# A change to a kernel

A Trainium2 kernel in raw Bass. Each change is traced through the code before it is run; then its result is given, and at the end why.

## The inputs

From the reference program:

~~~python
kernel_name = 'mk_xattn_ffn_d2_seqx_r8_e1b8ba'
~~~

The reference program's inputs, by name, type and shape:

~~~text
x: float32 [8, 128, 128]
ctx_1024: float32 [8, 120, 128]
L0_xattn_Wq: float32 [128, 128]
L0_xattn_bq: float32 [128]
L0_xattn_Wk: float32 [128, 128]
L0_xattn_bk: float32 [128]
L0_xattn_Wv: float32 [128, 128]
L0_xattn_bv: float32 [128]
L0_xattn_Wo: float32 [128, 128]
L0_xattn_bo: float32 [128]
L0_ffn_w_gate: float32 [512, 128]
L0_ffn_w_up: float32 [512, 128]
L0_ffn_w_down: float32 [128, 512]
L1_xattn_Wq: float32 [128, 128]
L1_xattn_bq: float32 [128]
L1_xattn_Wk: float32 [128, 128]
L1_xattn_bk: float32 [128]
L1_xattn_Wv: float32 [128, 128]
L1_xattn_bv: float32 [128]
L1_xattn_Wo: float32 [128, 128]
L1_xattn_bo: float32 [128]
L1_ffn_W1: float32 [512, 128]
L1_ffn_b1: float32 [512]
L1_ffn_W2: float32 [128, 512]
L1_ffn_b2: float32 [128]
L1_ffn_scale: float32 []
~~~

## The kernel

This version passes the check below. Parts that the changes do not touch are left out, as marked.

~~~python
from contextlib import ExitStack
import numpy as np
import concourse.bass as bass
from concourse import mybir
ALU = mybir.AluOpType
ACT = mybir.ActivationFunctionType
AX = mybir.AxisListType
F32 = mybir.dt.float32
F16 = mybir.dt.float16
BF16 = mybir.dt.bfloat16
B, S, D = 8, 128, 128
KK = 120
H, HD = 16, 8
L = 2
R = 32
G = H * R // 128
PER = H // G
LG = L * G
VW = HD + 1
VP = 2 * VW
INNER = 512
NC = INNER // 128
SCALE = 1.0 / float(np.sqrt(HD))
EPS = 1e-5
BIAS16 = 0x4200
ROUND = 1.5 * 2.0 ** 23 + BIAS16
# ... lines 27 to 32 stand in the diff
KVO = 4
KP = 3 * R + PER
KF = 2
# ... lines 36 to 38 left out
NP = 8
# ... lines 40 to 49 stand in the diff
        def ps(name, shape, dt=F32):
            return ctx.enter_context(nc.psum_tensor(name, shape, dt))
        def sem(name):
# ... lines 53 to 81 stand in the diff
        vx = sb("vx", [KK, B, L * H, VP])
# ... lines 83 to 87 left out
        xnt = sb("xnt", [128, 2, 128])
        qf = sb("qf", [128, 2, D])
        qx = sb("qx", [128, QR, G, 4, PER * HD], F16)
        qs = sb("qs", [128, QS, G, 128], F16)
        mxn = sb("mxn", [128, 2, 128], F16)
# ... lines 93 to 129 left out
        psA = ps("psA", [128, 2, 512])
        psB = ps("psB", [128, 2, 512])
        psO = ps("psO", [128, 512])
        psTw = ps("psT", [128, 512])
        psT = psTw[:, 0:256].bitcast(F16)
# ... lines 135 to 147 stand in the diff
        d_k1 = [sem(f"d_k1_{c}") for c in range(B // K1S)]
        d_sh = [sem("d_sh0"), sem("d_sh1")]
        s_init, s_kzero0, s_kzero, s_bqs, s_ozero = (sem(n) for n in (
            "s_init", "s_kzero0", "s_kzero", "s_bqs", "s_ozero"))
        s_mzero = sem("s_mzero")
# ... lines 153 to 155 left out
        s_tx, s_xnt, s_q, s_qf, s_qhi, s_qx = (sem(n) for n in (
            "s_tx", "s_xnt", "s_q", "s_qf", "s_qhi", "s_qx"))
        s_qta, s_qsa, s_a, s_max, s_tm, s_sh = (sem(n) for n in (
            "s_qta", "s_qsa", "s_a", "s_max", "s_tm", "s_sh"))
# ... lines 160 to 171 left out
        s_xh, s_xl, s_od, s_eb, s_w1e, s_w2e, s_hp, s_ht, s_y1 = (sem(n) for n in (
            "s_xh", "s_xl", "s_od", "s_eb", "s_w1e", "s_w2e", "s_hp", "s_ht", "s_y1"))
        s_fzero = sem("s_fzero")
        MAIN = range(1, 11)
        SECOND = range(11, 17)
        LAST = range(17, L * B + 13)
        def at(step, j, *args, n=L * B):
            if 0 <= j < n:
                step(j, *args)
# ... lines 181 to 199 stand in the diff
                sp.dma_start(hsel[:, :], half_sel).then_inc(d_b1, 16)
            def send_even(b):
                sp.wait_ge(s_xl, b + 1)
# ... lines 203 to 212 left out
            def send_kf(b, i0, i1):
                sp.wait_ge(s_kzero0, 1)
                sp.wait_ge(s_kfl, G * (b + 1))
                sp.wait_ge(s_kfh, G * (b + 1))
                for i in range(i0, i1):
                    sp.dma_start(kbd[i:3 * R:PER, i, :, b, :], kf[i:3 * R:PER, b, :, :]).then_inc(d_kf[b], 16)
# ... lines 219 to 228 left out
            def send_k1(c, part):
# ... lines 230 to 236 left out
                for i in range(PER):
                    sp.dma_start(kbd[part * R + i:part * R + R:PER, i, :, b0:b1, :],
                                 (kl if part == 1 else kh)[R * i:R * (i + 1), 1, b0 * KK:b1 * KK]).then_inc(d_k1[c], 16)
            def send_shift(j):
                sp.wait_ge(s_sh, j + 1)
# ... lines 242 to 253 stand in the diff
            send_k0(1, 0, 0, 4)
            send_shift(2)
# ... lines 256 to 301 left out
        def _(pool):
# ... lines 303 to 306 left out
            def zero_vx():
                pool.memset(vx[:, :, :, VP - 1:VP].rearrange("p b h r -> p (b h) r"), 1.0).then_inc(s_vz, 1)
                pool.memset(vx[:, :, :, 0:VW].rearrange("p b h r -> p (b h) r"), 0.0).then_inc(s_vz, 1)
                pool.memset(ones[:, :], 1.0).then_inc(s_vz, 1)
            def zero_kbd(c):
                b0, b1 = K0[c]
# ... lines 313 to 328 stand in the diff
                pool.tensor_copy(qx[:, j % QR, :, 0:2, :],
                                 q.unsqueeze(2).to_broadcast([128, G, 2, PER * HD])).then_inc(s_qhi, 1)
            def rstd(k):
                pool.wait_ge(s_ve, k + 1)
                if k == 0:
                    pool.wait_ge(s_init, 1)
                if RS <= k < L * B + RS:
                    pool.wait_ge(s_qf, k - RS + 1)
                elif k >= L * B + RS:
                    pool.wait_ge(s_xn, k - L * B - RS + 1)
                pool.tensor_tensor(rs[:, k % RS:k % RS + 1], ve[:, k % 2:k % 2 + 1], mhalf[:, :],
                                   ALU.pow).then_inc(s_rs, 1)
# ... lines 341 to 362 left out
            def add_bias(k):
# ... lines 364 to 369 left out
                col = (BI_O, BI_O + D, BI_2)[k // B]
# ... lines 371 to 378 stand in the diff
                add_bias(2 * B + b)
# ... lines 380 to 387 left out
            def part_odd(b):
# ... lines 389 to 392 left out
                if b >= 2:
# ... lines 394 to 411 stand in the diff
            rstd(4)
            add_bias(0)
            hi_q(3)
# ... lines 415 to 494 left out
            for t in LAST:
                at(hi_xn, t - 16, n=B)
                at(add_bias1, t - 15, n=B)
                at(rstd1, t - 15, n=B)
# ... lines 499 to 518 stand in the diff
                act.wait_ge(s_wr, 1)
                act.wait_ge(s_init, 4)
                for w in range(3):
# ... lines 522 to 548 stand in the diff
                act.wait_ge(s_kfl, G * (b + 1))
                act.wait_ge(s_kfh, G * (b + 1))
                for i in range(i0, i1):
                    act.dma_start(kbd[i:3 * R:PER, i, :, b, :], kf[i:3 * R:PER, b, :, :]).then_inc(d_kf[b], 16)
            def send_k0(c, part, i0, i1):
# ... lines 554 to 558 left out
                    act.wait_ge(s_kh, c + 1)
# ... lines 560 to 568 stand in the diff
                    act.wait_ge(s_vz, 3)
                act.copy(vx[:, b, :, VW:VW + HD], psO[0:KK, 0:256].rearrange("p (h d) -> p h d", d=HD)).then_inc(s_vx, 1)
            def copy_qsa(j):
                act.wait_ge(s_qta, j + 1)
                if j >= QS:
                    act.wait_ge(s_b, G * (j - QS + 1))
                act.copy(qs[:, j % QS, :, :], psT[:, :].rearrange("p (g s) -> p g s", g=G)).then_inc(s_qsa, 1)
            def exp(j, g):
                u = G * j + g
                act.wait_ge(s_b, u + 1)
                if u >= PR:
                    act.wait_ge(s_pv, u - PR + 1)
                act.activation(pt[:, u % PR, :], psB[0:KK, u % 2, :], ACT.Exp).then_inc(s_exp, 1)
# ... lines 582 to 633 left out
            def send_odd(b):
                act.wait_ge(s_xl, b + 1)
                act.wait_ge(s_xh, 2 * (b + 1))
# ... lines 637 to 675 stand in the diff
            copy_ot(0)
            copy_qsa(3)
            exp(1, 2)
            exp(1, 3)
            for t in MAIN:
# ... lines 681 to 687 stand in the diff
# ... lines 688 to 694 left out
                at(exp, t + 1, 3)
            for t in SECOND:
# ... lines 697 to 703 stand in the diff
                at(copy_ot, t)
                at(exp, t + 1, 1)
                at(exp, t + 1, 2)
# ... lines 707 to 712 left out
        def _(dve):
# ... lines 714 to 720 stand in the diff
                if k < B:
                    dve.wait_ge(d_x0 if b < 2 else d_x1, 16)
                else:
                    dve.wait_ge(s_x2 if k < 2 * B else s_x3, b + 1)
                dve.bn_stats(st[:, k % 2, :], x[:, b, :]).then_inc(s_st, 1)
                dve.wait_ge(s_st, k + 1)
                if k >= 2 * B + 2:
                    dve.wait_ge(s_xn, k - 2 * B - 1)
                dve.bn_aggr(mv[:, k % 2, :], st[:, k % 2, :]).then_inc(s_mv, 1)
                dve.wait_ge(s_mv, k + 1)
                if k >= 2:
                    dve.wait_ge(s_rs, k - 1)
                dve.tensor_scalar(ve[:, k % 2:k % 2 + 1], mv[:, k % 2, 1:2], EPS, None, ALU.add).then_inc(s_ve, 1)
# ... lines 734 to 746 left out
            def lo_k(ly, c):
# ... lines 748 to 750 left out
                dve.scalar_tensor_tensor(out=kl[:, ly, b0 * KK:b1 * KK], in0=psK[:, 0:(b1 - b0) * KK],
                                         scalar=kb[:, ly:ly + 1], in1=kh[:, ly, b0 * KK:b1 * KK],
                                         op0=ALU.add, op1=ALU.subtract).then_inc(s_kl, 1)
            def lo_k1(c):
# ... lines 755 to 768 stand in the diff
                dve.wait_ge(d_bias, 16)
                dve.tensor_tensor(bias[:, BI_O:BI_O + L * D], psO[:, 0:L * D], bias[:, BI_O:BI_O + L * D],
# ... lines 771 to 782 stand in the diff
            def row_max(j, g):
                u = G * j + g
                dve.wait_ge(s_a, u + 1)
                if j >= 2 and g == 0:
                    dve.wait_ge(s_tm, j - 1)
                dve.tensor_reduce(mxn[:, j % 2, g:H:G],
                                  psA[:, u % 2, 0:PER * KK].rearrange("p (i k) -> p i k", i=PER),
# ... lines 790 to 797 stand in the diff
# ... lines 798 to 910 left out
            def outer_weights(b):
# ... lines 912 to 914 left out
                dve.scalar_tensor_tensor(out=w2e[:, b % 2, :, :],
# ... lines 916 to 918 left out
                                         op0=ALU.mult, op1=ALU.add).then_inc(s_w2e, 1)
            def stats1(b):
                stats(2 * B + b)
# ... lines 922 to 928 stand in the diff
                                  rs[:, (L * B + b) % RS:(L * B + b) % RS + 1], ALU.subtract, ALU.mult).then_inc(s_xn, 1)
            def norm_ffn(b):
# ... lines 931 to 933 left out
                dve.tensor_scalar(xr[:, b % 2, :], x[:, b, :], fmv[:, b % 2, 0:1], frs[:, b % 2:b % 2 + 1],
# ... lines 935 to 977 stand in the diff
# ... lines 978 to 1020 left out
        def _(pe):
            read = {"psA0": None, "psA1": None, "psO": (s_ozero, 1), "psT": None, "psK": None, "psX": None}
            def take(bank, reader, count):
                if read[bank]:
                    pe.wait_ge(*read[bank])
                read[bank] = (reader, count)
            def project_k(ly, c):
# ... lines 1028 to 1035 left out
                pe.matmul(psK[:, 0:(b1 - b0) * KK], watt[:, ly * D:(ly + 1) * D], ctxt[:, b0 * KK:b1 * KK],
                          start=True, stop=True).then_inc(s_k, 1)
            def project_k1(c):
# ... lines 1039 to 1091 stand in the diff
                take("psO", s_bo, 1)
                for ly in range(L):
                    mm = pe.matmul(psO[:, ly * D:(ly + 1) * D], bvb[:, ly, :],
# ... lines 1095 to 1101 stand in the diff
                for g in range(G):
                    mm = pe.transpose(psT[:, g * 128:(g + 1) * 128],
                                      qx[:, j % QR, g, :, :].rearrange("p c n -> p (c n)"),
                                      i16[:, :])
                mm.then_inc(s_qta, 1)
# ... lines 1107 to 1122 stand in the diff
                                pe.wait_ge(d_k0[c], 16 * 3 * PER)
# ... lines 1124 to 1134 stand in the diff
                              maska[:, :].unsqueeze(1).to_broadcast([128, PER, KK]), start=True, stop=False)
                pe.matmul(psA[:, u % 2, 0:PER * KK], qs[0:KP, j % QS, g, :], kbd[:, :, g, b, :],
                          start=ly == 1, stop=True).then_inc(s_a, 1)
            def pass_b(j, g):
# ... lines 1139 to 1151 stand in the diff
                              skip_group_check=True)
                for i in range(PER):
                    mm = pe.matmul(psB[0:KK, u % 2, i * 128:(i + 1) * 128],
                                   kbd[:, i, g, b, :], qs[0:KP, j % QS, g, :],
                                   start=ly == 1, stop=True, skip_group_check=ly == 0)
                mm.then_inc(s_b, 1)
# ... lines 1158 to 1218 left out
            def pair_weights(b):
# ... lines 1220 to 1223 left out
                take(banks[1][0], s_w2e, b + 1)
                pe.matmul(banks[0][1], od[:, b % 2, 0, :], ev[:, b % 2, :], start=True, stop=True)
# ... lines 1226 to 1232 stand in the diff
                else:
                    pe.wait_ge(s_ht, NC * (b - 1))
                for c in range(NC):
                    mm = pe.matmul(psB[:, b % 2, c * 128:(c + 1) * 128], w1e[:, b % 2, c * 128:(c + 1) * 128],
                                   xnt[:, k % 2, :], start=True, stop=True)
                mm.then_inc(s_hp, 1)
            def outer(b):
                pe.wait_ge(s_w2e, b + 1)
                take("psX", s_x4, b + 1)
                for c in range(NC):
                    pe.wait_ge(s_ht, NC * b + c + 1)
                    mm = pe.matmul(psX[:, :], ht[:, b % 2, c, :], w2e[:, b % 2, c, :],
                                   start=c == 0, stop=c == NC - 1)
# ... lines 1246 to 1294 stand in the diff
            values(0, 3)
            pass_a(2, 1)
            for t in MAIN:
# ... lines 1298 to 1315 left out
                at(values, t, 1)
# ... lines 1317 to 1323 stand in the diff
                at(turn_qa, t + 2)
# ... lines 1325 to 1340 left out
                at(values, t, 2)
# ... lines 1342 to 1348 stand in the diff
                at(outer, t - 17, n=B)
                at(turn_xn1, t - 14, n=B)
def kernel(**inputs):
# ... lines 1352 to 1361 left out
    mask = _np.where(keys > rows, -1e30, 0.0).astype(_ml.bfloat16)[ORDER]
    eye = _np.eye(128, dtype=_np.float32)
    paired = _np.arange(D).reshape(G // 2, 2, PER, HD).transpose(0, 2, 1, 3).reshape(D)
# ... lines 1365 to 1388 stand in the diff
    arrays, args = {}, []
# ... lines 1390 to 1392 left out
        args.append(nc.dram_tensor(name, v.shape, _mybir.dt.from_np(v.dtype), kind="ExternalInput").ap())
# ... lines 1394 to 1397 left out
~~~

## The check

Each version is built for the chip and then run in the instruction-level simulator with its race detector on. The run must end, and the outputs must be finite and agree with the reference within bounds. A version can fail by a data race, a semaphore race, a deadlock, NaN or inf, wrong values, a read of memory that it has not written, or a refusal by the build. The simulator fills memory that was never written with NaN and refuses most reads of bytes that still belong to an earlier tile.

## Change 1, to the kernel above

~~~diff
--- before.py
+++ after.py
@@ -27,6 +27,7 @@
 TINY = 1e-5
 QMAX = 127.0
 QR = 2
+QV = 1
 QS = 4
 RS = 4
 PR = 6
@@ -40,10 +41,14 @@
 PAIRS = [(a, half) for a in range(NC) for half in range(2)]
 ORDER = [1 + 2 * a + 2 * NC * half for a, half in PAIRS] + [2 + 2 * a + 2 * NC * half for a, half in PAIRS]
 ORDER += [t for t in range(S) if t not in ORDER]
-W_KV, W_Q, W_O = 0, 512, 768
-BI_Q, BI_O, BI_2, BI_S = 0, 256, 512, 640
-BI_N = 641
-def build(nc, x_in, ctx_t, w_kf, w_att, w_ffn0, w_ffn1, bias_row, b1_col, id32, mask_a, mask_b, bias_k, bias_v, k_one, half_sel, out):
+W_Q, W_O = 512, 640
+BI_Q, BI_O, BI_2, BI_S = 0, 128, 384, 512
+BI_N = 513
+KI_B, KI_C = D, D + 6
+QI_W, QI_B, QI_X = D, 2 * D, 3 * D
+CI_A, CI_M, CI_V, CI_S = 0, KK // 2, KK // 2 + 64, KK // 2 + 66
+CI_N = CI_S + PER
+def build(nc, x_in, k_in, q_in, c_in, w_att, w_ffn0, w_ffn1, bias_row, b1_col, k_one, half_sel, out):
     with ExitStack() as ctx:
         def sb(name, shape, dt=F32):
             return ctx.enter_context(nc.sbuf_tensor(name, shape, dt))
@@ -53,29 +58,29 @@
             return ctx.enter_context(nc.semaphore(name))
         x = sb("x", [128, B, D])
         xb = sb("xb", [128, B, D])
-        ctxt = sb("ctxt", [128, B * KK])
-        watt = sb("watt", [128, 1024])
+        ki = sb("ki", [128, KI_C + B * KK])
+        wkf, kb, ctxt = ki[:, 0:D].rearrange("p (g n) -> p g n", g=G), ki[:, KI_B:KI_C], ki[:, KI_C:KI_C + B * KK]
+        qi = sb("qi", [128, QI_X + B * S])
+        i32, wq0, bq0, xt = qi[:, 0:D], qi[:, QI_W:QI_B], qi[:, QI_B:QI_X], qi[:, QI_X:QI_X + B * S]
+        ci = sb("ci", [128, CI_N])
+        maska, maskb = ci[:, CI_A:CI_M].bitcast(BF16), ci[0:KK, CI_M:CI_V].bitcast(BF16)
+        bvc, sel = ci[:, CI_V:CI_S], ci[0:KP, CI_S:CI_N]
+        watt = sb("watt", [128, 896])
         wf0 = sb("wf0", [128, 3, INNER])
         wf1 = sb("wf1", [128, 2, INNER])
         bias = sb("bias", [128, BI_N])
         b1c = sb("b1c", [128, NC])
-        i32 = sb("i32", [128, 128])
         i16 = sb("i16", [128, 128], F16)
         ibf = sb("ibf", [128, 128], BF16)
-        maska = sb("maska", [128, KK], BF16)
-        maskb = sb("maskb", [KK, 128], BF16)
         ones = sb("ones", [128, 128])
         mhalf = sb("mhalf", [128, 1])
         magic = sb("magic", [128, 1])
         nmagic = sb("nmagic", [128, 1])
         bqs = sb("bqs", [128, L * D])
         cen = sb("cen", [128, 128])
-        wkf = sb("wkf", [128, G, 3 * R])
         wqc = sb("wqc", [128, L * D])
-        bvc = sb("bvc", [128, L])
         bvb = sb("bvb", [128, L, D])
-        kb = sb("kb", [128, L + G])
-        kf = sb("kf", [3 * R, KF, G, KK], F16)
+        kf = sb("kf", [KP, KF, G, KK], F16)
         kh = sb("kh", [128, L, B * KK], F16)
         kl = sb("kl", [128, L, B * KK], F16)
         kbd = sb("kbd", [KP, PER, G, B, KK], F16)
@@ -135,13 +140,14 @@
         psK = ps("psK", [128, 512])
         psX = ps("psX", [128, 128])
         warm = sb("warm", [128, INNER], BF16)
-        d_x0, d_x1, d_ctx0, d_ctx1, d_wkf, d_wkv, d_wq, d_wo, d_bq, d_bias, d_i32, d_maska, d_maskb, d_kb, d_bvc = (
-            sem(n) for n in ("d_x0", "d_x1", "d_ctx0", "d_ctx1", "d_wkf", "d_wkv", "d_wq", "d_wo", "d_bq", "d_bias",
-                             "d_i32", "d_maska", "d_maskb", "d_kb", "d_bvc"))
+        scr = sb("scr", [128, 1])
+        d_x0, d_x1, d_xt0, d_xt1, d_ki, d_ctx1, d_qi, d_ci, d_wkv, d_wo, d_bias = (sem(n) for n in (
+            "d_x0", "d_x1", "d_xt0", "d_xt1", "d_ki", "d_ctx1", "d_qi", "d_ci", "d_wkv", "d_wo", "d_bias"))
+        s_qv, s_qvh, s_kxd, s_kxa, s_kxp, s_kone = (sem(n) for n in ("s_qv", "s_qvh", "s_kxd", "s_kxa", "s_kxp", "s_kone"))
         s_warm, s_vz, s_cen, s_cq, s_wqc, s_id, s_bvb, s_vb, s_bo = (sem(n) for n in (
             "s_warm", "s_vz", "s_cen", "s_cq", "s_wqc", "s_id", "s_bvb", "s_vb", "s_bo"))
         d_wf0, d_wf1, d_b1, d_out = sem("d_wf0"), sem("d_wf1"), sem("d_b1"), sem("d_out")
-        d_kone0, d_kone1 = sem("d_kone0"), sem("d_kone1")
+        d_kone = sem("d_kone")
         d_kf = [sem(f"d_kf{b}") for b in range(KF)]
         s_kf, s_kfh, s_kfl = (sem(n) for n in ("s_kf", "s_kfh", "s_kfl"))
         d_k0 = [sem(f"d_k0_{c}") for c in range(len(K0))]
@@ -181,19 +187,16 @@
         block = ctx.enter_context(nc.Block())
         @block.sync
         def _(sp):
-            xv = x_in.rearrange("b s d -> s b d")
-            def ones_of(b0, b1):
-                return k_one[:, :, b0 * KK:b1 * KK]
-            sp.dma_start(ctxt[:, 0:KF * KK], ctx_t[:, 0:KF * KK]).then_inc(d_ctx0, 16)
-            sp.dma_start(x[:, 0:2, :], xv[:, 0:2, :]).then_inc(d_x0, 16)
-            sp.dma_start(watt[:, W_Q:W_O], w_att[:, W_Q:W_O]).then_inc(d_wq, 16)
-            sp.dma_start(maska[:, :], mask_a).then_inc(d_maska, 16)
-            sp.dma_start(kbd[3 * R:KP, :, :, 0:KF, :].rearrange("p i g b k -> p (i g) (b k)"), ones_of(0, KF)).then_inc(d_kone0, 16)
-            sp.dma_start(ctxt[:, KF * KK:B * KK], ctx_t[:, KF * KK:B * KK]).then_inc(d_ctx1, 16)
+            sp.dma_start(ki[:, 0:KI_C + KK], k_in[:, 0:KI_C + KK]).then_inc(d_ki, 16)
+            sp.dma_start(x[:, 0:2, :].rearrange("p b d -> p (b d)"), x_in[:, 0:2 * D]).then_inc(d_x0, 16)
+            sp.dma_start(ci[:, :], c_in).then_inc(d_ci, 16)
+            sp.dma_start(ki[:, KI_C + KK:KI_C + B * KK], k_in[:, KI_C + KK:KI_C + B * KK]).then_inc(d_ctx1, 16)
             def load_x():
-                sp.dma_start(x[:, 2:B, :], xv[:, 2:B, :]).then_inc(d_x1, 16)
+                sp.dma_start(x[:, 2:B, :].rearrange("p b d -> p (b d)"), x_in[:, 2 * D:B * D]).then_inc(d_x1, 16)
+            def load_ones():
+                sp.dma_start(kbd[3 * R:KP, :, :, 1:B, :].rearrange("p i g b k -> p (i g) (b k)"), k_one).then_inc(d_kone, 16)
             def load_wo():
-                sp.dma_start(watt[:, W_O:1024], w_att[:, W_O:1024]).then_inc(d_wo, 16)
+                sp.dma_start(watt[:, W_Q:896], w_att[:, W_Q:896]).then_inc(d_wo, 16)
             def load_ffn1():
                 sp.dma_start(wf1[:, :, :], w_ffn1.rearrange("p (a n) -> p a n", a=2)).then_inc(d_wf1, 16)
                 sp.dma_start(b1c[:, :], b1_col).then_inc(d_b1, 16)
@@ -242,12 +245,11 @@
                 if j >= QS:
                     sp.wait_ge(s_qsa, j + 1)
                 sp.dma_start(qs[3 * R:KP, j % QS, :, :], sht[:, j % 2, :]).then_inc(d_sh[j % 2], 16)
+            load_ones()
             load_x()
-            send_kf(0, 0, 2)
+            send_kf(1, 0, 2)
+            load_wo()
             send_k0(0, 0, 0, 4)
-            load_wo()
-            send_kf(1, 0, 2)
-            send_shift(0)
             send_k0(0, 2, 0, 4)
             send_k0(0, 1, 0, 4)
             send_shift(1)
@@ -313,16 +315,14 @@
                 pool.memset(kbd[0:3 * R, :, :, b0:b1, :].rearrange("p i g b k -> p (i g) (b k)").bitcast(F32),
                             0.0).then_inc(s_kzero, 1)
             def center():
-                pool.wait_ge(d_i32, 16)
+                pool.wait_ge(d_qi, 16)
                 pool.tensor_scalar(cen[:, :], i32[:, :], 1.0 / D, None, ALU.subtract).then_inc(s_cen, 1)
             def identities():
-                pool.wait_ge(d_i32, 16)
+                pool.wait_ge(d_qi, 16)
                 pool.tensor_copy(i16[:, :], i32[:, :]).then_inc(s_id, 1)
                 pool.tensor_copy(ibf[:, :], i32[:, :]).then_inc(s_id, 1)
             def hi_q(j):
                 pool.wait_ge(s_qf, j + 1)
-                if j == 0:
-                    pool.wait_ge(s_init, 4)
                 if j >= QR:
                     pool.wait_ge(s_qta, j - QR + 1)
                 q = qf[:, j % 2, :].rearrange("p (g n) -> p g n", g=G)
@@ -371,8 +371,14 @@
                 pool.tensor_tensor(xb[:, b, :], x[:, b, :], bias[:, col:col + D], ALU.add).then_inc(s_xb, 1)
             def split_q(j):
                 q = qf[:, j % 2, :].rearrange("p (g n) -> p g n", g=G)
-                pool.wait_ge(s_qhi, j + 1)
+                pool.wait_ge(s_qhi, j - QV + 1)
                 pool.tensor_tensor(qx[:, j % QR, :, 2, :], q, qx[:, j % QR, :, 0, :], ALU.subtract).then_inc(s_qx, 1)
+            def spread_kp(g):
+                pool.wait_ge(d_ci, 16)
+                pool.wait_ge(s_kone, 1)
+                pool.wait_ge(s_kfl, g + 1)
+                pool.tensor_tensor(kbd[:, :, g, 0, :], kf[:, 0, g, :].unsqueeze(1).to_broadcast([KP, PER, KK]),
+                                   sel[:, :].unsqueeze(2).to_broadcast([KP, PER, KK]), ALU.mult).then_inc(s_kxp, 1)
             def rstd1(b):
                 rstd(2 * B + b)
             def add_bias1(b):
@@ -394,18 +400,17 @@
                     pool.wait_ge(s_eb, b - 1)
                 pool.tensor_tensor(od[0:3 * NP, b % 2, :, :], oa[:, b % 2, :].unsqueeze(1).to_broadcast([3 * NP, 2, D]),
                                    hsel[:, :].unsqueeze(2).to_broadcast([3 * NP, 2, D]), ALU.mult).then_inc(s_od, 1)
-            zero_vx()
             center()
             rstd(0)
+            identities()
+            zero_vx()
+            rstd(1)
+            spread_kp(3)
+            hi_q(1)
+            split_q(1)
             zero_kbd(0)
-            identities()
-            hi_q(0)
-            split_q(0)
-            rstd(1)
             rstd(2)
-            hi_q(1)
             rstd(3)
-            split_q(1)
             hi_q(2)
             split_q(2)
             zero_kbd(1)
@@ -499,20 +504,23 @@
                 at(part_odd, t - 17, n=B)
         @block.scalar
         def _(act):
-            act.dma_start(wkf[:, :, :], w_kf).then_inc(d_wkf, 16)
-            act.dma_start(i32[:, :], id32).then_inc(d_i32, 16)
-            act.dma_start(kb[:, :], bias_k).then_inc(d_kb, 16)
-            act.dma_start(bias[:, BI_Q:BI_O], bias_row[:, BI_Q:BI_O].to_broadcast([128, BI_O - BI_Q])).then_inc(d_bq, 16)
+            act.dma_start(qi[:, 0:QI_B], q_in[:, 0:QI_B]).then_inc(d_qi, 16)
+            act.dma_start(qi[:, QI_B:QI_X + 2 * S], q_in[:, QI_B:QI_X + 2 * S]).then_inc(d_xt0, 16)
+            act.wait_ge(s_init, 1)
+            act.activation(scr[:, :], mhalf[:, :], ACT.Exp)
             def load_wv():
                 act.dma_start(watt[:, 0:W_Q], w_att[:, 0:W_Q]).then_inc(d_wkv, 16)
-            def load_late():
-                act.dma_start(maskb[:, :], mask_b).then_inc(d_maskb, 16)
-                act.dma_start(bvc[:, :], bias_v).then_inc(d_bvc, 16)
+            def load_xt():
+                act.dma_start(qi[:, QI_X + 2 * S:QI_X + B * S], q_in[:, QI_X + 2 * S:QI_X + B * S]).then_inc(d_xt1, 16)
             def load_bias():
-                act.dma_start(bias[:, BI_O:BI_N], bias_row[:, BI_O:BI_N].to_broadcast([128, BI_N - BI_O])).then_inc(
-                    d_bias, 16)
-            def load_ones():
-                act.dma_start(kbd[3 * R:KP, :, :, KF:B, :].rearrange("p i g b k -> p (i g) (b k)"), k_one[:, :, KF * KK:B * KK]).then_inc(d_kone1, 16)
+                act.dma_start(bias[:, :], bias_row).then_inc(d_bias, 16)
+            def spread_ka(g):
+                act.wait_ge(s_kone, 1)
+                act.wait_ge(d_ci, 16)
+                act.wait_ge(s_kfl, g + 1)
+                for i in range(PER):
+                    mm = act.activation(kbd[:, i, g, 0, :], kf[:, 0, g, :], ACT.Copy, scale=sel[:, i:i + 1])
+                mm.then_inc(s_kxa, 1)
             def load_ffn0():
                 act.dma_start(wf0[:, :, :], w_ffn0.rearrange("p (a n) -> p a n", a=3)).then_inc(d_wf0, 16)
             def scale_weights():
@@ -522,27 +530,25 @@
                     act.activation(wtmp[:, w, :], wf0[:, w, :], ACT.Identity, bias=magic[:, :],
                                    scale=wrec[:, w:w + 1]).then_inc(s_wt, 1)
             def copy_xnt(k):
-                act.wait_ge(s_tx, k + 1)
-                if k >= 2:
+                act.wait_ge(s_tx, k - B + 1)
+                if k >= B + 2:
                     act.wait_ge(s_q, min(k - 1, L * B))
                 if k >= 2 * B + 2:
                     act.wait_ge(s_hp, k - 2 * B - 1)
                 act.copy(xnt[:, k % 2, :], psX[:, :] if k < 2 * B else psT[:, 0:256].bitcast(F32)).then_inc(s_xnt, 1)
+            def copy_x1(b):
+                copy_xnt(B + b)
             def hi_k(ly, c):
                 b0, b1 = (K0, K1)[ly][c]
                 n = ly * len(K0) + c
                 act.wait_ge(s_k, n + 1)
-                if n == 0:
-                    act.wait_ge(d_kb, 16)
                 act.activation(kh[:, ly, b0 * KK:b1 * KK], psK[:, 0:(b1 - b0) * KK], ACT.Identity,
                                bias=kb[:, ly:ly + 1], scale=1.0).then_inc(s_kh, 1)
             def hi_k1(c):
                 hi_k(1, c)
             def hi_kf(b, g):
                 act.wait_ge(s_kf, G * b + g + 1)
-                if b == 0 and g == 0:
-                    act.wait_ge(d_kb, 16)
-                act.activation(kf[:, b, g, :], (psA, psB)[g // 2][0:3 * R, g % 2, 0:KK], ACT.Identity,
+                act.activation(kf[0:3 * R, b, g, :], psB[0:3 * R, b, g * KK:(g + 1) * KK], ACT.Identity,
                                bias=kb[0:3 * R, L + g:L + g + 1], scale=1.0).then_inc(s_kfh, 1)
             def send_kf(b, i0, i1):
                 act.wait_ge(s_kzero0, 1)
@@ -560,9 +566,12 @@
                 for i in range(i0, i1):
                     act.dma_start(kbd[part * R + i:part * R + R:PER, i, :, b0:b1, :],
                                   (kl if part == 1 else kh)[R * i:R * (i + 1), 0, b0 * KK:b1 * KK]).then_inc(d_k0[c], 16)
-            def center_copy():
-                act.wait_ge(s_cq, 1)
-                act.activation(wqc[:, :], psO[:, 0:L * D], ACT.Copy, scale=SCALE).then_inc(s_wqc, 1)
+            def center_copy(ly):
+                act.wait_ge(s_cq, ly + 1)
+                act.activation(wqc[:, ly * D:(ly + 1) * D], psO[:, ly * D:(ly + 1) * D], ACT.Copy, scale=SCALE).then_inc(s_wqc, 1)
+            def shift_first():
+                act.wait_ge(s_tm, 1)
+                act.copy(qs[3 * R:KP, 0, :, :], psT[3 * R:KP, :].rearrange("p (g s) -> p g s", g=G)).then_inc(s_sh, 1)
             def copy_v(b):
                 act.wait_ge(s_v, b + 1)
                 if b == 0:
@@ -637,39 +646,35 @@
                 if b >= 2:
                     act.wait_ge(s_od, b - 1)
                 act.dma_start(oa[:, b % 2, :], xhl[NP:2 * NP, b % 2, 1:4, :]).then_inc(d_oa[b % 2], 16)
+            hi_kf(0, 0)
+            hi_kf(0, 1)
+            center_copy(0)
             load_wv()
-            load_ffn0()
-            load_late()
-            hi_kf(0, 0)
-            copy_xnt(0)
-            center_copy()
-            hi_kf(0, 1)
             hi_kf(0, 2)
             hi_kf(0, 3)
+            spread_ka(1)
+            load_xt()
+            copy_qsa(0)
             hi_kf(1, 0)
-            send_kf(0, 2, 4)
-            copy_xnt(1)
-            hi_k(0, 0)
             hi_kf(1, 1)
-            copy_qsa(0)
-            load_ones()
-            copy_v(0)
             hi_kf(1, 2)
             hi_kf(1, 3)
-            copy_xnt(2)
+            load_bias()
             send_kf(1, 2, 4)
+            copy_qsa(1)
+            copy_v(0)
+            shift_first()
+            hi_k(0, 0)
+            load_ffn0()
+            exp(0, 0)
+            exp(0, 1)
+            copy_qsa(2)
+            center_copy(1)
             copy_v(1)
-            copy_qsa(1)
-            copy_xnt(3)
-            load_bias()
-            exp(0, 0)
-            copy_qsa(2)
+            exp(0, 2)
+            exp(0, 3)
+            hi_k(0, 1)
             scale_weights()
-            exp(0, 1)
-            exp(0, 2)
-            copy_xnt(4)
-            hi_k(0, 1)
-            exp(0, 3)
             copy_ov(0)
             exp(1, 0)
             exp(1, 1)
@@ -681,7 +686,7 @@
                 at(copy_up, t - 2, n=B)
                 at(hi_k1, t - 2, n=2)
                 at(copy_ov, t)
-                at(copy_xnt, t + 4)
+                at(copy_x1, t - 4, n=B)
                 at(copy_v, t + 1, n=B)
                 at(exp, t + 1, 0)
                 at(copy_qsa, t + 3)
@@ -697,7 +702,7 @@
                 at(copy_xnt1, t - 15, n=B)
                 at(copy_ov, t)
                 at(send_odd, t - 13, n=B)
-                at(copy_xnt, t + 4)
+                at(copy_x1, t - 4, n=B)
                 at(copy_qsa, t + 3)
                 at(exp, t + 1, 0)
                 at(gelu, t - 16, n=B)
@@ -714,7 +719,8 @@
             dve.memset(warm[:, :], 1.0).then_inc(s_warm, 1)
             dve.memset(psO[:, :], 0.0).then_inc(s_ozero, 1)
             dve.memset(mxn[:, :, :].rearrange("p a n -> p (a n)").bitcast(F32), 0.0).then_inc(s_mzero, 1)
-            dve.memset(kbd[0:3 * R, :, :, 0:KF, :].rearrange("p i g b k -> p (i g) (b k)").bitcast(F32),
+            dve.memset(kf[3 * R:KP, 0, :, :], 1.0).then_inc(s_kone, 1)
+            dve.memset(kbd[0:3 * R, :, :, 1:KF, :].rearrange("p i g b k -> p (i g) (b k)").bitcast(F32),
                        0.0).then_inc(s_kzero0, 1)
             def stats(k):
                 b = k % B
@@ -755,14 +761,31 @@
                 lo_k(1, c)
             def lo_kf(b, g):
                 dve.wait_ge(s_kfh, G * b + g + 1)
-                dve.scalar_tensor_tensor(out=kf[R:2 * R, b, g, :], in0=(psA, psB)[g // 2][R:2 * R, g % 2, 0:KK],
+                dve.scalar_tensor_tensor(out=kf[R:2 * R, b, g, :], in0=psB[R:2 * R, b, g * KK:(g + 1) * KK],
                                          scalar=kb[R:2 * R, L + g:L + g + 1], in1=kf[R:2 * R, b, g, :],
                                          op0=ALU.add, op1=ALU.subtract).then_inc(s_kfl, 1)
-            def scale_bq():
-                dve.wait_ge(d_bq, 16)
-                dve.tensor_scalar(bqs[:, :], bias[:, BI_Q:BI_Q + L * D], SCALE, None, ALU.mult).then_inc(s_bqs, 1)
+            def scale_bq(ly):
+                dve.wait_ge(*((d_xt0, 16), (d_bias, 16))[ly])
+                dve.tensor_scalar(bqs[:, ly * D:(ly + 1) * D], (bq0[:, :], bias[:, BI_Q:BI_Q + D])[ly], SCALE, None,
+                                  ALU.mult).then_inc(s_bqs, 1)
+            def spread_kd(g):
+                dve.wait_ge(d_ci, 16)
+                dve.wait_ge(s_kone, 1)
+                dve.wait_ge(s_kfl, g + 1)
+                dve.tensor_tensor(kbd[:, :, g, 0, :], kf[:, 0, g, :].unsqueeze(1).to_broadcast([KP, PER, KK]),
+                                  sel[:, :].unsqueeze(2).to_broadcast([KP, PER, KK]), ALU.mult).then_inc(s_kxd, 1)
+            def hi_qv(j):
+                dve.wait_ge(s_qf, j + 1)
+                dve.wait_ge(s_init, 4)
+                q = qf[:, j % 2, :].rearrange("p (g n) -> p g n", g=G)
+                dve.tensor_copy(qx[:, j % QR, :, 0:2, :],
+                                q.unsqueeze(2).to_broadcast([128, G, 2, PER * HD])).then_inc(s_qvh, 1)
+            def split_qv(j):
+                q = qf[:, j % 2, :].rearrange("p (g n) -> p g n", g=G)
+                dve.wait_ge(s_qvh, j + 1)
+                dve.tensor_tensor(qx[:, j % QR, :, 2, :], q, qx[:, j % QR, :, 0, :], ALU.subtract).then_inc(s_qv, 1)
             def spread_bv():
-                dve.wait_ge(d_bvc, 16)
+                dve.wait_ge(d_ci, 16)
                 dve.tensor_copy(bvb[:, :, :], bvc[:, :].unsqueeze(2).to_broadcast([128, L, D])).then_inc(s_bvb, 1)
             def output_bias():
                 dve.wait_ge(s_vb, 1)
@@ -771,12 +794,14 @@
                                   ALU.add).then_inc(s_bo, 1)
             def scale_q(j):
                 ly = j // B
-                if j == 0:
-                    dve.wait_ge(s_bqs, 1)
+                if j % B == 0:
+                    dve.wait_ge(s_bqs, ly + 1)
                 dve.wait_ge(s_q, j + 1)
                 dve.wait_ge(s_rs, j + 1)
-                if j >= 2:
-                    dve.wait_ge(s_qx, j - 1)
+                if 2 <= j < QV + 2:
+                    dve.wait_ge(s_qv, j - 1)
+                elif j >= 2:
+                    dve.wait_ge(s_qx, j - 1 - QV)
                 dve.scalar_tensor_tensor(out=qf[:, j % 2, :], in0=psX[:, :], scalar=rs[:, j % RS:j % RS + 1],
                                          in1=bqs[:, ly * D:(ly + 1) * D], op0=ALU.mult,
                                          op1=ALU.add).then_inc(s_qf, 1)
@@ -790,8 +815,8 @@
                                   AX.X, ALU.max, negate=True).then_inc(s_max, 1)
             def copy_shift(j):
                 dve.wait_ge(s_tm, j + 1)
-                if j >= 2:
-                    dve.wait_ge(d_sh[j % 2], 16 * (j // 2))
+                if j >= 3:
+                    dve.wait_ge(d_sh[j % 2], 16 * ((j - 1) // 2))
                 dve.tensor_copy(sht[:, j % 2, :], psT[0:H, 0:128]).then_inc(s_sh, 1)
             def divide(j):
                 o = psK[:, 0:256].rearrange("p (n v) -> p n v", v=R)
@@ -922,7 +947,7 @@
             def norm1(b):
                 dve.wait_ge(s_rs, L * B + b + 1)
                 if b >= 2:
-                    dve.wait_ge(s_tx, L * B + b - 1)
+                    dve.wait_ge(s_tx, B + b - 1)
                     dve.wait_ge(s_xl, b - 1)
                     dve.wait_ge(s_xh, 2 * (b - 1))
                 dve.tensor_scalar(xn[:, b % 2, :], x[:, b, :], mv[:, b % 2, 0:1],
@@ -935,43 +960,47 @@
                                   ALU.subtract, ALU.mult).then_inc(s_xr, 1)
             def residual1(b):
                 residual(2 * B + b)
+            lo_kf(0, 0)
             stats(0)
-            stats(1)
-            scale_bq()
-            lo_kf(0, 0)
             lo_kf(0, 1)
+            spread_kd(0)
+            scale_bq(0)
             lo_kf(0, 2)
+            spread_kd(2)
             lo_kf(0, 3)
             scale_q(0)
+            hi_qv(0)
+            split_qv(0)
+            stats(1)
             lo_kf(1, 0)
-            stats(2)
-            spread_bv()
+            lo_kf(1, 1)
+            lo_kf(1, 2)
+            lo_kf(1, 3)
+            row_max(0, 0)
+            row_max(0, 1)
             scale_q(1)
-            lo_kf(1, 1)
-            stats(3)
-            row_max(0, 0)
-            lo_kf(1, 2)
-            row_max(0, 1)
-            lo_kf(1, 3)
             row_max(0, 2)
             row_max(0, 3)
+            stats(2)
             lo_k(0, 0)
-            copy_shift(0)
             scale_q(2)
+            stats(3)
+            row_max(1, 0)
+            row_max(1, 1)
+            spread_bv()
+            row_max(1, 2)
+            row_max(1, 3)
+            copy_shift(1)
             weight_means()
             stats(4)
             weight_scales()
-            row_max(1, 0)
-            row_max(1, 1)
             output_bias()
-            row_max(1, 2)
-            row_max(1, 3)
             stats(5)
-            copy_shift(1)
             scale_q(3)
             clip_weights()
             lo_k(0, 1)
             row_max(2, 0)
+            scale_bq(1)
             for t in MAIN:
                 at(lo_k1, t - 3, n=2)
                 at(x_step, t - 2, n=B)
@@ -1039,53 +1068,60 @@
                 project_k(1, c)
             def project_kf(b, g):
                 if b == 0 and g == 0:
-                    pe.wait_ge(d_ctx0, 16)
-                    pe.wait_ge(d_wkf, 16)
-                if g < 2:
-                    take(f"psA{g}", s_kfl, G * b + g + 1)
-                elif b > 0:
-                    pe.wait_ge(s_kfl, G * (b - 1) + g + 1)
-                pe.matmul((psA, psB)[g // 2][0:3 * R, g % 2, 0:KK], wkf[:, g, :], ctxt[:, b * KK:(b + 1) * KK],
-                          start=True, stop=True).then_inc(s_kf, 1)
+                    pe.wait_ge(d_ki, 16)
+                if b == 1 and g == 0:
+                    pe.wait_ge(d_ctx1, 16)
+                for c in range(3):
+                    mm = pe.matmul(psB[R * c:R * c + R, b, g * KK:(g + 1) * KK], wkf[:, g, :], ctxt[:, b * KK:(b + 1) * KK],
+                                   start=True, stop=True)
+                mm.then_inc(s_kf, 1)
             def project_v(b):
                 if b == 0:
                     pe.wait_ge(d_wkv, 16)
-                    pe.wait_ge(d_ctx0, 16)
-                if b == KF:
+                    pe.wait_ge(d_ki, 16)
+                if b == 1:
                     pe.wait_ge(d_ctx1, 16)
                 take("psO", s_vx, b + 1)
                 pe.matmul(psO[0:KK, 0:256], ctxt[:, b * KK:(b + 1) * KK], watt[:, 2 * D:4 * D],
                           start=True, stop=True).then_inc(s_v, 1)
             def turn_xn(k):
                 b = k % B
-                if k < B:
-                    pe.wait_ge(d_x0 if b < 2 else d_x1, 16)
-                    pe.wait_ge(d_i32, 16)
-                elif k < L * B:
+                if k < L * B:
                     pe.wait_ge(s_x2, b + 1)
                 else:
                     pe.wait_ge(s_xn, b + 1)
-                take("psX" if k < 2 * B else "psT", s_xnt, k + 1)
+                take("psX" if k < 2 * B else "psT", s_xnt, k - B + 1)
                 pe.transpose(psX[:, :] if k < 2 * B else psT[:, 0:256].bitcast(F32),
                              x[:, b, :] if k < 2 * B else xn[:, b % 2, :], i32[:, :]).then_inc(s_tx, 1)
+            def turn_x1(b):
+                turn_xn(B + b)
             def project_q(j):
-                if j == 0:
-                    pe.wait_ge(s_wqc, 1)
-                pe.wait_ge(s_xnt, j + 1)
+                if j % B == 0:
+                    pe.wait_ge(s_wqc, j // B + 1)
+                if j < B:
+                    if j == 0:
+                        pe.wait_ge(d_xt0, 16)
+                    if j == 2:
+                        pe.wait_ge(d_xt1, 16)
+                else:
+                    pe.wait_ge(s_xnt, j - B + 1)
                 take("psX", s_qf, j + 1)
                 c = (j // B) * D
-                pe.matmul(psX[:, :], xnt[:, j % 2, :], wqc[:, c:c + D], start=True, stop=True).then_inc(s_q, 1)
+                pe.matmul(psX[:, :], xt[:, j * S:(j + 1) * S] if j < B else xnt[:, j % 2, :], wqc[:, c:c + D], start=True, stop=True).then_inc(s_q, 1)
             def warm_up(k, n):
                 if k == 0:
                     pe.wait_ge(s_warm, 1)
-                    pe.wait_ge(s_ozero, 1)
                 for _ in range(n):
-                    pe.matmul(psO[:, :], warm[:, 0:128], warm[:, :], start=True, stop=True)
-            def center_q():
-                pe.wait_ge(d_wq, 16)
-                pe.wait_ge(s_cen, 1)
-                take("psO", s_wqc, 1)
-                pe.matmul(psO[:, 0:L * D], cen[:, :], watt[:, W_Q:W_Q + L * D], start=True, stop=True).then_inc(s_cq, 1)
+                    pe.matmul(psTw[:, :], warm[:, 0:128], warm[:, :], start=True, stop=True)
+            def center_q(ly):
+                if ly == 0:
+                    pe.wait_ge(d_qi, 16)
+                    pe.wait_ge(s_cen, 1)
+                else:
+                    pe.wait_ge(d_wo, 16)
+                take("psO", s_wqc, ly + 1)
+                pe.matmul(psO[:, ly * D:(ly + 1) * D], cen[:, :], wq0[:, :] if ly == 0 else watt[:, W_Q:W_Q + D],
+                          start=True, stop=True).then_inc(s_cq, 1)
             def value_bias():
                 pe.wait_ge(d_wo, 16)
                 pe.wait_ge(s_bvb, 1)
@@ -1095,7 +1131,10 @@
                                    watt[:, W_O + ly * D:W_O + (ly + 1) * D], start=True, stop=True)
                 mm.then_inc(s_vb, 1)
             def turn_qa(j):
-                pe.wait_ge(s_qx, j + 1)
+                if j < QV:
+                    pe.wait_ge(s_qv, j + 1)
+                else:
+                    pe.wait_ge(s_qx, j - QV + 1)
                 if j == 0:
                     pe.wait_ge(s_id, 2)
                 take("psT", s_qsa, j + 1)
@@ -1107,16 +1146,22 @@
             def turn_m(j):
                 pe.wait_ge(s_max, G * (j + 1))
                 take("psT", s_sh, j + 1)
+                if j == 1:
+                    pe.wait_ge(s_mzero, 1)
                 if j == 0:
-                    pe.wait_ge(s_mzero, 1)
-                pe.transpose(psT[:, 0:128], mxn[:, j % 2, :], i16[:, :]).then_inc(s_tm, 1)
+                    for g in range(G):
+                        mm = pe.transpose(psT[3 * R:KP, g * 128:(g + 1) * 128], mxn[:, 0, g:H:G], i16[:, :])
+                    mm.then_inc(s_tm, 1)
+                else:
+                    pe.transpose(psT[:, 0:128], mxn[:, j % 2, :], i16[:, :]).then_inc(s_tm, 1)
             def pass_a(j, g):
                 ly, b, u = j // B, j % B, G * j + g
                 lg = ly * G + g
                 if g == 0:
                     pe.wait_ge(s_qsa, j + 1)
-                    if ly == 0 and b < KF:
-                        pe.wait_ge(d_kf[b], 16 * PER)
+                    if j == 1:
+                        pe.wait_ge(d_kf[1], 16 * PER)
+                        pe.wait_ge(d_kone, 16)
                     if ly == 0:
                         for c, (b0, b1) in enumerate(K0):
                             if b0 == b:
@@ -1124,11 +1169,9 @@
                     elif b % K1S == 0:
                         pe.wait_ge(d_k1[b // K1S], 16 * 3 * PER)
                     if j == 0:
-                        pe.wait_ge(d_maska, 16)
-                        pe.wait_ge(s_id, 2)
-                        pe.wait_ge(d_kone0, 16)
-                    if j == KF:
-                        pe.wait_ge(d_kone1, 16)
+                        pe.wait_ge(d_ci, 16)
+                if j == 0:
+                    pe.wait_ge(*((s_kxd, 1), (s_kxa, 1), (s_kxd, 2), (s_kxp, 1))[g])
                 take(f"psA{u % 2}", s_max, u + 1)
                 if ly == 0:
                     pe.matmul(psA[:, u % 2, 0:PER * KK], ibf[:, :],
@@ -1139,13 +1182,14 @@
                 ly, b, u = j // B, j % B, G * j + g
                 lg = ly * G + g
                 if g == 0:
-                    pe.wait_ge(d_sh[j % 2], 16 * (j // 2 + 1))
                     if j == 0:
-                        pe.wait_ge(d_maskb, 16)
+                        pe.wait_ge(s_sh, 1)
+                    else:
+                        pe.wait_ge(d_sh[j % 2], 16 * ((j + 1) // 2))
                 if u >= 2:
                     pe.wait_ge(s_exp, u - 1)
                 else:
-                    pe.wait_ge(s_kfl, G * (KF - 1) + 2 + u + 1)
+                    pe.wait_ge(s_kfl, G * (u + 1))
                 if ly == 0:
                     pe.matmul(psB[0:KK, u % 2, :], ibf[0:KK, 0:KK],
                               maskb[:, :].unsqueeze(1).to_broadcast([KK, PER, 128]), start=True, stop=True,
@@ -1226,7 +1270,7 @@
                 pe.matmul(banks[1][1], od[:, b % 2, 1, :], ev[:, b % 2, :], start=True, stop=True).then_inc(s_eb, 1)
             def inner(b):
                 k = 2 * B + b
-                pe.wait_ge(s_xnt, k + 1)
+                pe.wait_ge(s_xnt, k - B + 1)
                 pe.wait_ge(s_w1e, b + 1)
                 if b < 2:
                     pe.wait_ge(s_exp, G * L * B)
@@ -1246,49 +1290,46 @@
                 mm.then_inc(s_y1, 1)
             def turn_xn1(b):
                 turn_xn(2 * B + b)
-            warm_up(0, 5)
+            warm_up(0, 4)
             project_kf(0, 0)
             project_kf(0, 1)
-            center_q()
-            turn_xn(0)
+            center_q(0)
             project_kf(0, 2)
             project_kf(0, 3)
+            project_q(0)
             project_kf(1, 0)
-            project_q(0)
             project_kf(1, 1)
             project_kf(1, 2)
-            turn_xn(1)
+            project_kf(1, 3)
+            warm_up(1, 2)
+            turn_qa(0)
+            pass_a(0, 0)
+            project_q(1)
+            pass_a(0, 1)
+            project_v(0)
+            pass_a(0, 2)
+            turn_qa(1)
+            pass_a(0, 3)
             project_k(0, 0)
-            project_kf(1, 3)
-            turn_qa(0)
-            project_v(0)
-            project_q(1)
-            pass_a(0, 0)
-            pass_a(0, 1)
-            pass_a(0, 2)
-            turn_xn(2)
-            pass_a(0, 3)
+            turn_m(0)
+            pass_b(0, 0)
+            pass_a(1, 0)
+            pass_b(0, 1)
             project_q(2)
+            pass_a(1, 1)
+            turn_qa(2)
+            pass_b(0, 2)
+            pass_a(1, 2)
+            pass_b(0, 3)
+            pass_a(1, 3)
+            center_q(1)
             project_v(1)
-            turn_m(0)
-            turn_qa(1)
-            turn_xn(3)
             value_bias()
-            pass_a(1, 0)
+            turn_m(1)
             weight_sums()
-            pass_b(0, 0)
-            turn_qa(2)
             project_q(3)
-            pass_a(1, 1)
-            pass_b(0, 1)
-            pass_a(1, 2)
-            pass_a(1, 3)
-            pass_b(0, 2)
             project_k(0, 1)
-            turn_m(1)
             values(0, 0)
-            pass_b(0, 3)
-            turn_xn(4)
             values(0, 1)
             values(0, 2)
             pass_a(2, 0)
@@ -1317,7 +1358,7 @@
                 at(values, t, 2)
                 at(values, t, 3)
                 at(pass_a, t + 2, 0)
-                at(turn_xn, t + 4)
+                at(turn_x1, t - 4, n=B)
                 at(pass_a, t + 2, 1)
                 at(project_v, t + 1, n=B)
             for t in SECOND:
@@ -1342,7 +1383,7 @@
                 at(values, t, 3)
                 at(pass_a, t + 2, 1)
                 at(turn_xn1, t - 14, n=B)
-                at(turn_xn, t + 4)
+                at(turn_x1, t - 4, n=B)
             for t in LAST:
                 at(inner, t - 16, n=B)
                 at(pair_weights, t - 15, n=B)
@@ -1365,24 +1406,28 @@
     heads = _np.arange(D).reshape(G, PER, HD)
     turned = heads.transpose(1, 2, 0).reshape(D)
     asked = heads.transpose(0, 2, 1).reshape(D)
+    consts = _np.zeros((128, CI_N), _np.float32)
+    consts[:, CI_A:CI_M] = mask.view(_np.float32)
+    consts[0:KK, CI_M:CI_V] = _np.ascontiguousarray(mask.T).view(_np.float32)
+    consts[:, CI_V:CI_S] = _np.stack([a[f"L{l}_xattn_bv"][paired] for l in range(L)], axis=1)
+    consts[0:KP, CI_S:CI_N] = _np.arange(KP)[:, None] % PER == _np.arange(PER)[None, :]
     data = {
-        "x_in": a["x"][:, ORDER, :],
-        "ctx_t": a["ctx_1024"].transpose(2, 0, 1).reshape(D, B * KK),
-        "w_kf": _np.tile(a["L0_xattn_Wk"].T[:, asked].reshape(D, G, 1, R), (1, 1, 3, 1)).reshape(D, G, 3 * R),
+        "x_in": a["x"][:, ORDER, :].transpose(1, 0, 2).reshape(S, B * D),
+        "k_in": _np.concatenate([a["L0_xattn_Wk"].T[:, asked],
+            _np.stack([a[f"L{l}_xattn_bk"][turned] for l in range(L)], axis=1),
+            _np.tile(a["L0_xattn_bk"][heads.transpose(2, 1, 0).reshape(R, G)], (4, 1)),
+            a["ctx_1024"].transpose(2, 0, 1).reshape(D, B * KK)], axis=1),
+        "q_in": _np.concatenate([eye, a["L0_xattn_Wq"].T[:, asked], _np.tile(a["L0_xattn_bq"][asked], (128, 1)),
+            a["x"][:, ORDER, :].transpose(2, 0, 1).reshape(D, B * S)], axis=1),
+        "c_in": consts,
         "w_att": _np.concatenate([a[f"L{l}_xattn_Wk"].T[:, turned] for l in range(L)] + [a[f"L{l}_xattn_Wv"].T for l in range(L)]
-            + [a[f"L{l}_xattn_Wq"].T[:, asked] for l in range(L)] + [a[f"L{l}_xattn_Wo"].T[paired] for l in range(L)], axis=1),
+            + [a["L1_xattn_Wq"].T[:, asked]] + [a[f"L{l}_xattn_Wo"].T[paired] for l in range(L)], axis=1),
         "w_ffn0": _np.concatenate([a["L0_ffn_w_gate"].T, a["L0_ffn_w_up"].T, chunks(a["L0_ffn_w_down"].T)], axis=1),
         "w_ffn1": _np.concatenate([a["L1_ffn_W1"].T, chunks(a["L1_ffn_W2"].T)], axis=1),
-        "bias_row": _np.concatenate([a[f"L{l}_xattn_bq"][asked] for l in range(L)] + [a[f"L{l}_xattn_bo"] for l in range(L)]
-            + [a["L1_ffn_b2"], a["L1_ffn_scale"].reshape(1)])[None, :],
+        "bias_row": _np.tile(_np.concatenate([a["L1_xattn_bq"][asked]] + [a[f"L{l}_xattn_bo"] for l in range(L)]
+            + [a["L1_ffn_b2"], a["L1_ffn_scale"].reshape(1)])[None, :], (128, 1)),
         "b1_col": a["L1_ffn_b1"].reshape(NC, 128).T,
-        "id32": eye,
-        "mask_a": mask,
-        "mask_b": mask.T,
-        "bias_k": _np.concatenate([_np.stack([a[f"L{l}_xattn_bk"][turned] for l in range(L)], axis=1),
-            _np.tile(a["L0_xattn_bk"][heads.transpose(2, 1, 0).reshape(R, G)], (4, 1))], axis=1),
-        "bias_v": _np.stack([a[f"L{l}_xattn_bv"][paired] for l in range(L)], axis=1),
-        "k_one": _np.repeat(_np.eye(PER, dtype=_np.float16), G * B * KK, axis=1).reshape(PER, PER * G, B * KK),
+        "k_one": _np.repeat(_np.eye(PER, dtype=_np.float16), G * (B - 1) * KK, axis=1).reshape(PER, PER * G, (B - 1) * KK),
         "half_sel": _np.array([[half == h for h in range(2)] for _, half in PAIRS for _ in range(3)], _np.float32),
     }
     nc = _bacc.Bacc("TRN2", target_bir_lowering=False, num_devices=1)
~~~

### Trace

1. Hunks in order.
- Constants: QV=1; bias loses BQ0; new KI/QI/CI offsets, CI_N=130.
- Buffers: ki, qi, ci hold aliases wkf, kb, ctxt, i32, wq0, bq0, xt, maska, maskb, bvc, sel; kf grows to KP=100 rows; scr is new.
- Semaphores: d_ki, d_qi, d_ci, d_xt0/1, d_kone, s_qv, s_qvh, s_kx*, s_kone.
- SP: new loads; send_kf(0) and send_shift(0) go.
- Pool: spread_kp; split_q/hi_q start at j=1.
- ACT: spread_ka, shift_first, center_copy(ly), copy_x1; hi_kf reads psB bank b.
- DVE: kf ones, spread_kd, hi_qv, split_qv, split scale_bq; lo_kf reads psB bank b.
- PE: project_kf makes three 32-row matmuls in psB bank b; project_q uses xt; turn_m(0) makes four transposes; new prologue order.
- Host arrays are packed to match.

2. Packed shapes. G=4, PER=4, KP=100. CI_A:CI_M is 60 fp32 (120 bf16), CI_M:CI_V is 64 fp32 (128 bf16), CI_V:CI_S is 2=L, then 4 columns of sel. KI_C=134: 128 weights and L+G=6 biases. q_in is 128+128+128+1024 columns, as QI_X says. w_att is 256+256+128+256=896. bias_row is 128+256+128+1=513. All agree.

3. Block-diagonal keys of b=0. Does the product rebuild what the DMA wrote? Column order `heads.transpose(0, 2, 1)` gives row p = d*4+i, and sel is 1 where p%4==i. Rows 96..99 are 1.0 from `dve.memset(kf[3 * R:KP, 0, :, :], 1.0)`, so they become the identity. Readers wait for s_kone and `s_kfl, g + 1`, and s_kfl follows s_kfh. PE waits `((s_kxd, 1), (s_kxa, 1), (s_kxd, 2), (s_kxp, 1))[g]`: DVE makes g=0 then g=2, ACT makes g=1, Pool g=3. Rows 96..99 for b≥1 come from d_kone, awaited at j=1, and k_one has (B-1)*KK columns. Closed.

4. Query split. DVE makes j=0 and counts s_qv; Pool makes j=1 as s_qx 1. turn_qa(1) waits s_qx 1, split_q(1) waits s_qhi 1. scale_q(2) waits s_qv 1, scale_q(3) waits `s_qx, j - 1 - QV` = 1, which is split_q(1). j=9 waits s_qx 7, split_q(7). hi_q(1) lost `s_init, 4`, but it waits s_qf 2, produced after hi_qv(0), which waited s_init 4. Closed.

5. First shift. turn_m(0) puts head i of group g at psT partition 96+i, columns g*128 on; 4*128 fp16 fill the 512 of psT. Start partition 96 is a legal column tile. shift_first overwrites qs rows 96..99 of slot 0 after s_tm 1, which follows s_max 4 and so the four pass_a(0) reads. Can copy_shift(1) on DVE meet the wait s_sh≥1 first? turn_qa(2) takes psT on s_sh 1 before turn_m(1), so s_tm 2 cannot come earlier. d_sh: j=1 waits 16, j=2 waits 16 on the other semaphore, j=3 waits 32. copy_shift(3) waits 16, copy_shift(4) waits 16. These match the sends.

6. Layer-1 turns. turn_x1(0) is k=8, s_tx 1, s_xnt 1; project_q(8) waits s_xnt 1. copy_xnt(10) waits s_q 9, the last read of slot 0. norm1(2) waits s_tx 9 = turn_xn(16). The calls at t-4 cover t=4..11. Counts agree.

7. Prologue cycles. PE reaches turn_qa(0) with no wait on psB readers. s_qv 1 needs scale_q(0), fed by center_copy(0), project_q(0), scale_bq(0), rstd(0); all precede it. DVE then passes lo_kf(1,*) after ACT copy_qsa(0), which needs only turn_qa(0). pass_a(0,2) and (0,3) need s_max 1 and 2; those row_max calls precede scale_q(2). turn_qa(2) needs s_qx 2, from scale_q(2), which follows lo_k(0,0), hi_k(0,0), shift_first, turn_m(0), all earlier on PE. psO goes s_wqc 1, s_vx 1, s_wqc 2, s_vx 2; center_copy(1) precedes copy_v(1) on ACT. project_v(1) therefore runs. No printed cycle appears; the bodies of weight_sums and values are left out.

8. New loads. ctxt b=0 comes under d_ki, b≥1 under d_ctx1, awaited at `b == 1 and g == 0`. xt j=0,1 under d_xt0, j≥2 under d_xt1. bq0 is read after d_xt0; BQ of layer 1 after d_bias. kb arrives with d_ki, before any s_kf. Each read has its writer.

9. psB in project_kf. All four g of one b now land in one 2 KiB bank: `psB[R * c:R * c + R, b, g * KK:(g + 1) * KK]`, 4*120=480 columns. The replaced code put g into four banks and waited for s_kfl before reusing one. Columns are disjoint, and start=True clears only bits, so no value is lost by bytes.

10. Does anything order PE's next write against the ACT read? hi_kf(0,0) waits `s_kf, G * b + g + 1` = 1 and reads `psB[0:3 * R, b, ...]`, quadrants 0..2 of bank 0. project_kf(0,1) is issued directly behind project_kf(0,0) with no `take` and no wait, and writes quadrants 0..2 of bank 0. In b=1 the four projections run with no wait after the d_ctx1 one. Nothing orders hi_kf(0,0) against project_kf(0,1).

11. ACT against DVE: lo_kf(0,0) waits s_kfh 1 and reads quadrant 1 of bank 0. hi_kf(0,1) waits only s_kf 2 and reads quadrants 0..2 of the same bank. Neither waits for the other. The Trainium skill's PSUM page says any two different engines among TensorE, ScalarE and VectorE on one bank and quadrant at once raise PSUM_COLLISION, disjoint columns and read against read included, and asks for ordering by bank × quadrant.

12. Does pass_b add to it? u=0 waits s_kfl 4 and u=1 waits s_kfl 8, so each psB bank is drained before scores enter it. That part closes.

13. Other banks. psO, psT, psX go through `take`; psA starts free since project_kf left it; warm_up writes psTw before its first reader exists. These close.

14. Weighing. Waits, counts, layouts and byte-level order hold in the printed lines. The one open place is the shared psB bank in steps 10 and 11, at the very start of the kernel. If the detector judges PSUM by bank, it should fire there first; if it judges only overlapping bytes, the version would run through with right values. The forecast is a PSUM bank conflict between project_kf, hi_kf and lo_kf, held with moderate confidence.

Verdict before the run: it fails with a data race (chance of passing: 46 in 100).

### Result

The version failed with a data race.

~~~text
PsumBankConflict: PSUM bank conflict (core 0): Activation READ(psB) and the earlier PE WRITE(psB) both use PSUM bank 2, partitions 0-31, and nothing orders them: the earlier instruction is PE instruction #8 and engine Activation is only synchronized with PE instructions through #7.
Prior Instruction I-2376 :  PE Matmult out=[dt.float32@psB_set+120:[[1024, 32], [1, 120]]] in=[dt.float32@ki_set+134:[[1094, 128], [1, 120]], dt.float32@ki_set+32:[[1094, 128], [1, 32]]] start_tensor_calc=True stop_tensor_calc=True tile_size=(128, 32) tile_position=(0, 0) 
Current Instruction I-643 : ACT Activation wait:S[s_kf]>=1 out=[dt.float16@kf_set:[[960, 96], [1, 120]]] in=[dt.float32@psB_set:[[1024, 96], [1, 120]], dt.float32@ki_set+130:[[1094, 96], [1, 1]], 1, 0] func=ActivationFunctionType.Identity  update:S[s_kfh]++1
~~~

## Trying a fix

Step 10 found this fault: I-643, hi_kf(0,0), counts PE through #7 (four warm-ups, three matmuls), while #8 is project_kf(0,1) at psB+120 in bank 2. Step 11 adds the hi_kf/lo_kf pair. Separate g banks and drained reuse cure both.

~~~diff
--- before.py
+++ after.py
@@ -549,5 +549,5 @@
             def hi_kf(b, g):
                 act.wait_ge(s_kf, G * b + g + 1)
-                act.activation(kf[0:3 * R, b, g, :], psB[0:3 * R, b, g * KK:(g + 1) * KK], ACT.Identity,
+                act.activation(kf[0:3 * R, b, g, :], (psA, psB)[g // 2][0:3 * R, g % 2, 0:KK], ACT.Identity,
                                bias=kb[0:3 * R, L + g:L + g + 1], scale=1.0).then_inc(s_kfh, 1)
             def send_kf(b, i0, i1):
@@ -762,5 +762,5 @@
             def lo_kf(b, g):
                 dve.wait_ge(s_kfh, G * b + g + 1)
-                dve.scalar_tensor_tensor(out=kf[R:2 * R, b, g, :], in0=psB[R:2 * R, b, g * KK:(g + 1) * KK],
+                dve.scalar_tensor_tensor(out=kf[R:2 * R, b, g, :], in0=(psA, psB)[g // 2][R:2 * R, g % 2, 0:KK],
                                          scalar=kb[R:2 * R, L + g:L + g + 1], in1=kf[R:2 * R, b, g, :],
                                          op0=ALU.add, op1=ALU.subtract).then_inc(s_kfl, 1)
@@ -1072,6 +1072,10 @@
                 if b == 1 and g == 0:
                     pe.wait_ge(d_ctx1, 16)
+                if g < 2:
+                    take(f"psA{g}", s_kfl, G * b + g + 1)
+                elif b > 0:
+                    pe.wait_ge(s_kfl, G * (b - 1) + g + 1)
                 for c in range(3):
-                    mm = pe.matmul(psB[R * c:R * c + R, b, g * KK:(g + 1) * KK], wkf[:, g, :], ctxt[:, b * KK:(b + 1) * KK],
+                    mm = pe.matmul((psA, psB)[g // 2][R * c:R * c + R, g % 2, 0:KK], wkf[:, g, :], ctxt[:, b * KK:(b + 1) * KK],
                                    start=True, stop=True)
                 mm.then_inc(s_kf, 1)
@@ -1190,5 +1194,5 @@
                     pe.wait_ge(s_exp, u - 1)
                 else:
-                    pe.wait_ge(s_kfl, G * (u + 1))
+                    pe.wait_ge(s_kfl, G * (KF - 1) + 2 + u + 1)
                 if ly == 0:
                     pe.matmul(psB[0:KK, u % 2, :], ibf[0:KK, 0:KK],
~~~

Each g gets its own bank, and b=1 reuses it only after s_kfl 1 to 4, available before copy_qsa(0). pass_a waits for s_kfl 5 and 6, pass_b for 7 and 8; their producers need neither pass, so no cycle appears. Matching reader addresses preserve values. The main risk is a later fault in the rewritten prologue or left-out bodies, hidden by this early stop. Chance of passing: 77 in 100.

The patched version passed the check.

The run confirms the bank map, the waits and the counts together; it tested no hunk alone, and the patched version was not run on a chip. The patch cures the fault. It gives up the single psB bank per b and adds waits: `project_kf(1, g)` waits for group g of b=0, `pass_a(0, 0)` for s_kfl 5, `pass_a(0, 1)` for s_kfl 6, and `pass_b(0, 0)` for s_kfl 7 in place of 4. Keeping the one-bank layout with an s_kfl wait before each next projection into the same bank would need a new program order too. With the printed order, `project_kf(1, 1)` would wait for s_kfl 5, hence for `hi_kf(1, 0)`, which ACT runs only after `copy_qsa(0)`; that needs `turn_qa(0)`, which PE issues only after `project_kf(1, 3)`. This would be a deadlock.

## Why change 1 failed

The rule that decides the case is in the Trainium skill's PSUM page: accesses of two engines must be ordered by bank × quadrant, not by address. The page measured such pairs at disjoint columns: PSUM_COLLISION, with wrong reads. On a chip the error can therefore be raised, and the read be wrong, when the accesses overlap in time. Before change 1, a separate bank for each g and the s_kfl waits protected these lines.

The trace in hindsight. The forecast was right. Steps 9 and 10 decided it. One wording in step 7 is false: "all earlier on PE". lo_k(0,0) runs on DVE, and hi_k(0,0) and shift_first on ACT; their PE producers, `project_k(0, 0)` and `turn_m(0)`, are what PE issues before turn_qa(2). The conclusion there stands. Step 7 also left the bodies of weight_sums and values open. The result settles step 14's doubt: the detector judges by bank. Step 11's second conflict was not reported; the patched version lacks it, since `lo_kf(0, 0)` and `hi_kf(0, 1)` use different banks there.

To carry over. When a change packs several matmul results into one PSUM bank, check that any two accesses by different engines to the same bank and quadrant are ordered, even where the columns are disjoint and even where both are reads.
